# A change to a kernel

A Trainium2 kernel in raw Bass. Each change is traced through the code before it is run; then its result is given, and at the end why.

## The inputs

From the reference program:

~~~python
kernel_name = 'mk_prb_d1_jaxref_r8_7d6433'
~~~

The reference program's inputs, by name, type and shape:

~~~text
L0_attn_x: float32 [8, 512, 128]
L0_attn_W_Q: float32 [128, 128]
L0_attn_W_K: float32 [128, 128]
L0_attn_W_V: float32 [128, 128]
L0_attn_W_O: float32 [128, 128]
L0_ffn_Wg: float32 [8, 128]
L0_ffn_W1: float32 [8, 352, 128]
L0_ffn_W2: float32 [8, 128, 352]
L0_ffn_W3: float32 [8, 352, 128]
~~~

## The kernel

This version passes the check below. Parts that the changes do not touch are left out, as marked.

~~~python
from contextlib import ExitStack
import concourse.bass as bass
from concourse import mybir
F32 = mybir.dt.float32
BF16 = mybir.dt.bfloat16
I32 = mybir.dt.int32
ALU = mybir.AluOpType
ACT = mybir.ActivationFunctionType
AX = mybir.AxisListType
P = 128
B, L, D = 8, 512, 128
H, HD = 16, 8
NT = L // P
TILES = B * NT
E, HID, TOPK = 8, 352, 2
EPS = 1e-5
G = 4
GROUPS = H // G
STEPS = GROUPS * NT
PAIRS = H // 2
TERMS = 6
ROWS = 2 * TERMS * HD
MROWS = 2 * 3
RUNS = [(0, 3, 0), (3, 2, 1), (5, 1, 2)]
CHUNKS = -(-HID // P)
LAST = HID - (CHUNKS - 1) * P
XT = (TOPK * TILES * P + E * (P - 1)) // P
UNROLL = 8
XT += -XT % UNROLL
# ... lines 30 to 45 stand in the diff
        return 0 <= GROUPS * b + rel < GROUPS * B
    if kind == "count":
        return b == ROUTE
    return 0 <= b + rel < B
FIRST_BANK = {"xnT": 7, "v0": 0, "v1": 1, "q": 2, "qrot": 3, "k": 4, "krot": 5}
SHARES = [(0, NT), (NT, 2 * NT), (2 * NT, TILES)]
IDENTITY = 3
CONSTANTS = IDENTITY + 16
def place_of(h):
    return h % 2 * PAIRS + h // 2
ORDER = {}
for _b in range(-2, B + 1):
    for _u in USES:
        if active(_b, _u):
            ORDER[(_b, _u[2], _u[3])] = len(ORDER)
def at(base, slope, d):
    return base + slope * d if not isinstance(d, int) else base + slope * d
def block_kernel(nc, x, w_q, w_k, w_v, w_o, w_g, w1, w2, w3, cos_t, sin_t, own_head, out):
    with ExitStack() as ctx:
        def sb(name, shape, dt=F32):
            return ctx.enter_context(nc.sbuf_tensor(name, shape, dt))
        def sem(name):
            return ctx.enter_context(nc.semaphore(name))
        ps = ctx.enter_context(nc.psum_tensor("ps", [P, 8, 512], F32))
        ps_s = ps[:, 0:2, :]
        ps_m = ps[:, 2:6, :]
        ps_ctx = ps[:, 6, :]
        ps_misc = ps[:, 7, :]
        x_sb = sb("x_sb", [P, TILES, D])
        rows = sb("rows", [P, TILES, ROW])
        logits = sb("logits", [P, E, TILES])
        wqT, wkT = sb("wqT", [P, D]), sb("wkT", [P, D])
        wqr, wkr = sb("wqr", [P, D]), sb("wkr", [P, D])
        wvg = sb("wvg", [P, D + E])
        woT = sb("woT", [P, D])
        cos_sb, sin_sb = sb("cos_sb", [P, L]), sb("sin_sb", [P, L])
        ident = sb("ident", [P, P])
        ident_bf = sb("ident_bf", [P, P], BF16)
        w1_sb = sb("w1_sb", [P, E, HID])
        w3_sb = sb("w3_sb", [P, E, HID])
        w2_sb = sb("w2_sb", [P, E, CHUNKS, D])
# ... lines 87 to 90 left out
        xnT = sb("xnT", [P, L])
# ... lines 92 to 106 left out
        ctxnT = sb("ctxnT", [P, L])
        r_e, r_s, r_eq = sb("r_e", [P, E, TILES]), sb("r_s", [P, E, TILES]), sb("r_eq", [P, E, TILES])
        r_first, r_second = sb("r_first", [P, E, TILES]), sb("r_second", [P, E, TILES])
        r_top = sb("r_top", [P, 2, TILES])
# ... lines 111 to 114 left out
        r_cum = sb("r_cum", [P, E, TILES])
        r_zero = sb("r_zero", [P, E * TILES])
        cum_e = sb("cum_e", [P, E + 1])
        n_e, tl_e, tinc_e, off_e = (sb(n, [P, E]) for n in ("n_e", "tl_e", "tinc_e", "off_e"))
        r_cmp = sb("r_cmp", [P, E, TILES])
        ex_cmp = sb("ex_cmp", [1, XT, E - 1])
        ex_f = sb("ex_f", [1, XT])
        ex_i = sb("ex_i", [1, XT], I32)
        slot_f, slot = sb("slot_f", [P, 2, TILES]), sb("slot", [P, 2, TILES], I32)
        io_i = sb("io_i", [P, XT], I32)
        io_e = sb("io_e", [P, E])
        io_n = sb("io_n", [P, TILES])
        io_x = sb("io_x", [P, XT])
        dest = sb("dest", [P, TILES], I32)
        before = sb("before", [P, P], BF16)
        ones_bf = sb("ones_bf", [P, P], BF16)
        blank = sb("blank", [P, BLANKS, ROW])
        xt = [sb(f"xt{i}", [P, ROW]) for i in range(4)]
        xT = [xn[:, i, :] for i in range(4)]
# ... lines 134 to 136 left out
        hidT = [flat[:, 2 * HID + CHUNKS * P * i:2 * HID + CHUNKS * P * (i + 1)].rearrange("p (c n) -> p c n", n=P)
                for i in range(2)]
        y_sb = [v_stage[:, i, :] for i in range(4)]
        y_to = [sb(f"y_to{i}", [P, 1], I32) for i in range(UNROLL)]
        y_in = [a[:].rearrange("p k (t d) -> p k t d", t=NT) for a in (rope_a, rope_b)]
        slots = nc.dram_tensor("slots", (XT * P, ROW), F32).ap()
        results = nc.dram_tensor("results", ((2 * TILES + BLANKS) * P, D), F32).ap()
        terms = nc.dram_tensor("terms", (2, 2, TERMS, HD * H, L), BF16).ap()
        x_first, x_rest, w_loaded, ffn_w_loaded = sem("x_first"), sem("x_rest"), sem("w_loaded"), sem("ffn_w_loaded")
        consts = sem("consts")
        zeros_made, own_loaded = sem("zeros_made"), sem("own_loaded")
        rot_made = sem("rot_made")
        scores_made, probs_made = sem("scores_made"), sem("probs_made")
        pv_done, ctx_copied = sem("pv_done"), sem("ctx_copied")
        max_scores, max_found = sem("max_scores"), sem("max_found")
        max_split, max_rows = sem("max_split"), sem("max_rows")
        misc_filled, misc_emptied = sem("misc_filled"), sem("misc_emptied")
        xn_made, v_placed, q_split, k_split = sem("xn_made"), sem("v_placed"), sem("q_split"), sem("k_split")
        q_written, k_written, stacks_loaded = sem("q_written"), sem("k_written"), sem("stacks_loaded")
        rows_kept = sem("rows_kept")
# ... lines 157 to 163 stand in the diff
        xT_made, xT_copied = sem("xT_made"), sem("xT_copied")
        gate_done, up_done = sem("gate_done"), sem("up_done")
        gate_made, hid_made = sem("gate_made"), sem("hid_made")
        hT_made, hidT_copied, y_made, y_copied = sem("hT_made"), sem("hidT_copied"), sem("y_made"), sem("y_copied")
        y_loaded = [sem(f"y_loaded{i}") for i in range(2)]
        combined = sem("combined")
        stored = sem("stored")
        block = ctx.enter_context(nc.Block())
        x_dram = x.rearrange("b (t p) d -> b p t d", p=P)
# ... lines 173 to 178 left out
        def use_no(b, kind, rel, d):
            return at(ORDER[(b, kind, rel)], PER_BATCH, d)
        def bank(b, kind):
            return ps[:, FIRST_BANK[kind] if b < 0 and kind in FIRST_BANK else 7, :]
        def uses(b, s, slot):
            if b == -1:
                when = [(7, "A") if u[2] in FIRST_BANK else u[:2] for u in USES]
            else:
                when = [u[:2] for u in USES]
            return [u for u, w in zip(USES, when) if w == (s, slot) and active(b, u)]
        def pipeline(eng, step, experts):
            for b in (-2, -1):
                for s in range(STEPS):
# ... lines 192 to 194 left out
            with eng.Fori(0, (ROUTE - 1) // 2) as it:
                for u in (0, 1):
                    for s in range(5, STEPS):
# ... lines 198 to 200 left out
            for b in range(ROUTE - 1, B):
                for s in range(5 if b == ROUTE - 1 else 0, STEPS):
                    step(b, s, 0)
                    if (b, s) == (B - 1, EXPERTS_AT):
# ... lines 205 to 215 left out
        def peeled(j, d, n):
            return isinstance(d, int) and j < n
        @block.sync
        def _(sp):
# ... lines 220 to 236 left out
            def load_stacks(b, d):
                if b >= 2:
                    wait(sp, scores_made, at(4 * STEPS * (b - 1), 4 * STEPS, d))
# ... lines 240 to 246 left out
            def step(b, s, d):
# ... lines 248 to 264 left out
                for u in USES:
                    if u[0] == s and u[2] == "maxT" and active(b, u):
                        grp, n = GROUPS * b + u[3], use_no(b, "maxT", u[3], d)
                        wait(sp, misc_emptied, n + 1)
# ... lines 269 to 272 left out
                if (b, s) == (B - 1, EXPERTS_AT + 1):
                    for r in range(4):
                        wait(sp, y_sent[r], 16 * XT // 4)
# ... lines 276 to 296 left out
            def experts():
                wait(sp, second_sent, 16 * TILES)
                def tile(j, d):
                    if not peeled(j, d, 4):
                        wait(sp, xT_copied, d + (j - 3))
                    sp.dma_start(xt[j % 4][:], slots[bass.ds((d + j) * P, P), :]).then_inc(
# ... lines 303 to 305 left out
            wait(sp, misc_emptied, len(ORDER))
# ... lines 307 to 310 left out
        def _(pe):
            pe.wait_ge(w_loaded, 7 * 16)
            pe.wait_ge(consts, IDENTITY)
            def shared(b, u, d):
# ... lines 315 to 319 left out
                if b < 0 and kind in FIRST_BANK and kind != "xnT":
                    pe.wait_ge(misc_emptied, ORDER[(b, "xnT", 2)] + 1)
                elif ORDER[(b, kind, rel)] > 0:
                    pe.wait_ge(misc_emptied, n)
                if kind == "maxT":
                    pe.wait_ge(max_split, at(GROUPS * b + rel + 1, GROUPS, d))
                    dst = misc.bitcast(BF16)
                    for qb in range(NT):
                        last = nc.tensor.transpose(dst[0:3 * G, qb * P:(qb + 1) * P],
                                                   msplit[:, qb].rearrange("p g t -> p (g t)"), ident_bf[:])
                elif kind == "ctxT":
                    pe.wait_ge(ctx_copied, at(GROUPS * b + rel + 1, GROUPS, d))
                    for qb in range(NT):
                        last = nc.tensor.transpose(misc[:, qb * P:(qb + 1) * P],
                                                   ctx_sb[:, qb * P:(qb + 1) * P], ident[:])
                elif kind == "ctxnT":
                    for qb in range(NT):
                        last = nc.tensor.transpose(misc[:, qb * P:(qb + 1) * P], ctxn[:, qb, :], ident[:])
                elif kind == "out":
                    for qb in range(NT):
                        last = nc.tensor.matmul(misc[:, qb * P:(qb + 1) * P], ctxnT[:, qb * P:(qb + 1) * P],
                                                woT[:], start=True, stop=True)
                elif kind == "xnT":
                    pe.wait_ge(xn_made, at(b + rel + 1, 1, d))
                    for t in range(NT):
                        last = nc.tensor.transpose(misc[:, t * P:(t + 1) * P], xn[:, t, :], ident[:])
                elif kind == "count":
                    pe.wait_ge(r_chosen, 1)
                    m = r_mask[:].rearrange("p e t -> p (e t)")
                    nc.tensor.matmul(misc[:, 0:E * TILES], before[:], m, start=True, stop=True)
                    last = nc.tensor.matmul(misc[:, E * TILES:2 * E * TILES], ones_bf[:], m, start=True, stop=True)
                elif kind in ("v0", "v1"):
                    t0 = 2 * int(kind[1])
                    for t in (0, 1):
                        last = nc.tensor.matmul(misc[:, t * (D + E):(t + 1) * (D + E)],
                                                xnT[:, (t0 + t) * P:(t0 + t + 1) * P], wvg[:], start=True, stop=True)
                else:
                    w = {"q": wqT, "qrot": wqr, "k": wkT, "krot": wkr}[kind]
                    last = nc.tensor.matmul(misc[:], w[:], xnT[:], start=True, stop=True)
                last.then_inc(misc_filled, 1)
            def step(b, s, d):
# ... lines 361 to 367 left out
                if live and kb == 0:
                    pe.wait_ge(max_rows, at(32 * (GROUPS * b + g + 1), 32 * GROUPS, d))
                if find and s % (2 * NT) == 0 and mg == 0:
                    pe.wait_ge(stacks_loaded, at(64 * (grp // GROUPS + 1), 64, d))
                if (b, s) == (-1, 8):
                    pe.wait_ge(misc_emptied, ORDER[(b, "krot", 2)] + 1)
                def score(j):
# ... lines 375 to 377 left out
                    if n >= 2:
                        pe.wait_ge(probs_made, at(n - 1, 4 * STEPS, d))
# ... lines 380 to 383 left out
                def maxima(half):
# ... lines 385 to 387 left out
                    m = 2 * (NT * grp + kb) + half
                    if m >= 2:
                        pe.wait_ge(max_found, at(m - 1, 2 * STEPS, d))
                    for qb in (2 * half, 2 * half + 1):
                        last = nc.tensor.matmul(ps_m[:, qb, :], q_st[mb][0:ROWS, h // 2, qb * P:(qb + 1) * P],
                                                k_st[mb][0:ROWS, place_of(h), :], start=True, stop=True)
                    last.then_inc(max_scores, 1)
# ... lines 395 to 397 left out
                for u in uses(b, s, "A"):
# ... lines 399 to 402 left out
                n = STEPS * b + s - 1
                if 0 <= n < STEPS * B:
                    pb, ps_ = (b if s else b - 1) % 2, (s - 1) % STEPS
                    pg, pk = ps_ // NT, ps_ % NT
                    pe.wait_ge(probs_made, at(4 * (n + 1), 4 * STEPS, d))
                    if pk == 0 and n >= NT:
                        pe.wait_ge(ctx_copied, at(n // NT, GROUPS, d))
                    if pk == 0 and pg == 0:
                        pe.wait_ge(v_placed, at(n // STEPS + 1, 1, d))
                    for j in range(G):
                        last = nc.tensor.matmul(ps_ctx[32 * j:32 * j + 32, :], v_st[pb][:, pk, G * pg + j, :],
                                                probs[:, 4 * (ps_ % 2) + j, :], start=(pk == 0), stop=(pk == NT - 1))
                    last.then_inc(pv_done, 1)
                for u in uses(b, s, "B"):
# ... lines 417 to 423 stand in the diff
                pe.wait_ge(ctx_copied, GROUPS * (B - 1) + 2)
                def expert_of(j, d):
                    ap = ex_i[0:1, j:j + 1] if isinstance(d, int) else ex_i[0:1, bass.ds(d + j, 1)]
                    return pe.value_load(ap, min_val=0, max_val=E - 1)
                def turn(j, d):
                    pe.wait_ge(xt_loaded[j % 4], at(16 * (j // 4 + 1), 4, d))
                    if not peeled(j, d, 2):
                        pe.wait_ge(xT_copied, d + (j - 1))
                    nc.tensor.transpose(ps[:, 5 + 2 * (j % 2), 0:P], xt[j % 4][:, 0:D], ident[:]).then_inc(xT_made, 1)
                def up(j, e, k):
                    nc.tensor.matmul(ps[:, 2 * (j % 2) + k, 0:HID], xT[j % 4],
                                     (w1_sb, w3_sb)[k][:, bass.ds(e, 1), :].rearrange("p a n -> p (a n)"),
                                     start=True, stop=True).then_inc((gate_done, up_done)[k], 1)
                def turn_hidden(j, d):
                    pe.wait_ge(hid_made, d + (j + 1))
                    if not peeled(j, d, 1):
                        pe.wait_ge(hidT_copied, d + j)
                    for c in range(CHUNKS):
                        m = P if c < CHUNKS - 1 else LAST
                        last = nc.tensor.transpose(ps[0:m, 4, c * P:(c + 1) * P], hid[j % 2][:, c * P:c * P + m],
                                                   ident[:])
                    last.then_inc(hT_made, 1)
                def down(j, d):
                    e = expert[j] if j in expert else expert_of(j, d)
                    pe.wait_ge(hidT_copied, d + (j + 1))
                    if not peeled(j, d, 1):
                        pe.wait_ge(y_copied, d + j)
                    for c in range(CHUNKS):
                        m = P if c < CHUNKS - 1 else LAST
                        last = nc.tensor.matmul(ps[:, 6, 0:D], hidT[j % 2][0:m, c, :],
                                                w2_sb[0:m, bass.ds(e, 1), c, :].rearrange("p a n -> p (a n)"),
                                                start=(c == 0), stop=(c == CHUNKS - 1))
                    last.then_inc(y_made, 1)
                expert = {}
                def tile(j, d):
                    if j % UNROLL == 0:
                        expert.clear()
                        expert[j] = expert_of(j, d)
                    e = expert[j]
                    pe.wait_ge(xT_copied, d + (j + 1))
                    if not peeled(j, d, 2):
# ... lines 465 to 469 left out
                    if not peeled(j, d, 2):
                        down(j - 2, d)
                    if not (isinstance(d, int) and j >= XT - 2):
                        turn(j + 2, d)
                    if not peeled(j, d, 1):
# ... lines 475 to 478 left out
                down(XT - 2, 0)
                turn_hidden(XT - 1, 0)
                down(XT - 1, 0)
                pe.wait_ge(y_copied, XT)
            pipeline(pe, step, experts)
        @block.scalar
        def _(act):
            def shared(b, u, d):
                kind, rel = u[2], u[3]
                if kind not in ("maxT", "ctxnT", "xnT", "v0", "v1"):
# ... lines 489 to 492 left out
                if kind == "maxT":
                    if GROUPS * b + rel >= 1:
                        act.wait_ge(max_rows, at(32 * (GROUPS * b + rel), 32 * GROUPS, d))
                    nc.scalar.copy(mrow[:], misc.bitcast(BF16)[0:3 * G, 0:L]).then_inc(misc_emptied, 1)
                elif kind == "ctxnT":
                    nc.scalar.copy(ctxnT[:], misc[:]).then_inc(misc_emptied, 1)
                elif kind == "xnT":
                    nc.scalar.copy(xnT[:], misc[:]).then_inc(misc_emptied, 1)
                else:
                    t0 = 2 * int(kind[1])
                    if kind == "v0" and b + rel >= 1:
                        act.wait_ge(v_placed, at(b + rel, 1, d))
                    both = misc[:, 0:2 * (D + E)].rearrange("p (t n) -> p t n", t=2)
                    nc.scalar.copy(v_stage[:, t0:t0 + 2, :], both[:, :, 0:D])
                    nc.scalar.copy(logits[:, :, bass.ds(at(NT * (b + rel) + t0, NT, d), 2)],
                                   both[:, :, D:D + E].rearrange("p t e -> p e t")).then_inc(misc_emptied, 1)
            def step(b, s, d):
# ... lines 510 to 512 left out
                def exps(j0, j1):
                    for j in range(j0, j1):
                        n = 4 * (STEPS * b + s) + j
                        if j % 4 == 0 and n >= 8:
                            act.wait_ge(pv_done, at(n // 4 - 1, STEPS, d))
                        act.wait_ge(scores_made, at(n + 1, 4 * STEPS, d))
                        nc.scalar.activation(probs[:, n % 8, :], ps_s[:, j % 2, :], ACT.Exp,
                                             scale=float(HD) ** -0.5).then_inc(probs_made, 1)
                if live:
                    exps(0, 1)
                for u in uses(b, s - 1, "B"):
                    shared(b, u, d)
                n = STEPS * b + s - 1
                if n >= NT and n % NT == 0 and n // NT <= GROUPS * B and (b, s) != (B - 1, EXPERTS_AT + 1):
                    copy_context(n // NT - 1, b, d)
                if live:
                    exps(1, 4)
                for u in uses(b, s, "A"):
                    shared(b, u, d)
                if b < 0 and s == 7:
# ... lines 533 to 539 stand in the diff
                t0, t1 = SHARES[no]
                act.wait_ge(var_made, no + 1)
                nc.scalar.activation(root[:, t0:t1], var[:, t0:t1], ACT.Sqrt).then_inc(root_made, 1)
            def copy_context(grp, b, d):
                act.wait_ge(pv_done, at(NT * (grp + 1), STEPS, d))
                if grp >= 1:
                    act.wait_ge(misc_filled, ctx_use(grp - 1, b, d) + 1)
                nc.scalar.copy(ctx_sb[:], ps_ctx[:]).then_inc(ctx_copied, 1)
            def ctx_use(grp, b, d):
                for (bb, kind, rel), n in ORDER.items():
                    if kind == "ctxT" and GROUPS * bb + rel == grp:
                        return at(n, PER_BATCH, d)
            def experts():
                def tile(j, d):
                    act.wait_ge(gate_done, d + (j + 1))
                    if not peeled(j, d, 2):
                        act.wait_ge(hid_made, d + (j - 1))
                    nc.scalar.activation(gate[j % 2], ps[:, 2 * (j % 2), 0:HID], ACT.Silu).then_inc(gate_made, 1)
                    if not peeled(j, d, 1):
                        back(j - 1, d)
                def back(j, d):
                    act.wait_ge(hT_made, d + (j + 1))
                    if not peeled(j, d, 2):
                        act.wait_ge(y_made, d + (j - 1))
                    nc.scalar.copy(hidT[j % 2][:, 0:CHUNKS - 1, :],
                                   ps[:, 4, 0:(CHUNKS - 1) * P].rearrange("p (c n) -> p c n", n=P))
                    nc.scalar.copy(hidT[j % 2][0:LAST, CHUNKS - 1, :],
                                   ps[0:LAST, 4, (CHUNKS - 1) * P:CHUNKS * P]).then_inc(hidT_copied, 1)
                expert_loop(act, tile)
                back(XT - 1, 0)
            pipeline(act, step, experts)
        @block.vector
        def _(dve):
            count = [0]
            def link(ins, per=None):
# ... lines 575 to 584 left out
            def statistics(no):
                t0, t1 = SHARES[no]
                base = 4 * no
                for t in range(t0, t1):
                    last = nc.vector.bn_stats(stats[:, t, :], x_sb[:, t, :])
                link(last)
                dve.wait_ge(dve_seq, base + 1)
                for t in range(t0, t1):
                    last = nc.vector.bn_aggr(mv[:, t, :], stats[:, t, :])
                link(last)
                dve.wait_ge(dve_seq, base + 2)
                nc.vector.tensor_scalar(var[:, t0:t1], mv[:, t0:t1, 1], EPS, None, ALU.add).then_inc(var_made, 1)
# ... lines 597 to 603 left out
                nc.vector.tensor_scalar(root[:, t0:t1], root[:, t0:t1], 0.5, None, ALU.mult).then_inc(stat_seq, 1)
# ... lines 605 to 607 left out
            def rotated_weights():
                dve.wait_ge(w_loaded, 7 * 16)
                for src, dst in ((wqT, wqr), (wkT, wkr)):
                    s2, d2 = (a[:].rearrange("p (n two h) -> p n two h", two=2, h=PAIRS) for a in (src, dst))
                    nc.vector.tensor_scalar(d2[:, :, 0, :], s2[:, :, 1, :], -1.0, None, ALU.mult)
                    last = nc.vector.tensor_copy(d2[:, :, 1, :], s2[:, :, 0, :])
                last.then_inc(rot_made, 1)
            def layer_norm(b, d):
# ... lines 616 to 621 left out
                if b + 2 >= 1:
                    dve.wait_ge(misc_filled, use_no(b - 1, "xnT", 2, d) + 1)
                    dve.wait_ge(rows_kept, at(b + 2, 1, d))
                for t in range(NT):
                    nt = bass.ds(at(NT * (b + 2) + t, NT, d), 1)
                    last = nc.vector.tensor_scalar(xn[:, t, :], x_sb[:, nt, :].rearrange("p a n -> p (a n)"),
                                                   mv[:, nt, 0], rstd[:, nt], ALU.subtract, ALU.mult)
                last.then_inc(xn_made, 1)
                if b == -2:
                    rotated_weights()
            def split(qk):
# ... lines 633 to 637 left out
                nc.vector.tensor_tensor(parts[:, qk, 2, :], rs, parts[:, qk, 1, :], ALU.subtract).then_inc(
                    (q_split, k_split)[qk], 1)
            def shared(b, u, d):
                kind, rel = u[2], u[3]
                if kind in ("maxT", "ctxnT", "xnT", "v0", "v1"):
# ... lines 643 to 645 left out
                if kind == "ctxT":
                    g = (GROUPS + rel) % GROUPS
# ... lines 648 to 650 left out
                    nc.vector.tensor_tensor(
                        ctxn[:, :, g * G * HD:(g + 1) * G * HD].rearrange("p q (j c) -> p q j c", j=G),
                        t4[:, :, :, 0:HD], ctx_r[:].rearrange("p q (j one) -> p q j one", one=1).to_broadcast(
                            [P, NT, G, HD]), ALU.mult).then_inc(misc_emptied, 1)
                elif kind == "out":
# ... lines 656 to 658 left out
                    nc.vector.tensor_tensor(sl, ps_misc.rearrange("p (t n) -> p t n", t=NT), sl,
                                            ALU.add).then_inc(misc_emptied, 1)
                elif kind == "count":
                    place()
                else:
# ... lines 664 to 666 left out
                    nc.vector.tensor_tensor(dst, bank(b, kind), (cos_sb if kind in "qk" else sin_sb)[:],
                                            ALU.mult).then_inc(misc_emptied, 1)
                    if b == -2 and kind in ("qrot", "krot"):
                        dve.wait_ge(misc_emptied, ORDER[(-2, kind, 2)] + 1)
                        split(0 if kind == "qrot" else 1)
            def step(b, s, d):
                g, kb = s // NT, s % NT
                grp = GROUPS * b + g + 2
                def reduce(half):
                    m = 2 * (NT * grp + kb) + half
                    dve.wait_ge(max_scores, at(m + 1, 2 * STEPS, d))
                    nc.vector.tensor_reduce(negm[:, g % 2, 2 * half:2 * half + 2, kb],
                                            ps_m[:, 2 * half:2 * half + 2, :], axis=AX.X, op=ALU.max,
                                            negate=True).then_inc(max_found, 1)
                if 0 <= grp < GROUPS * B:
# ... lines 682 to 688 stand in the diff
                for u in uses(b, s, "A"):
                    shared(b, u, d)
                if 0 <= grp < GROUPS * B:
# ... lines 692 to 707 stand in the diff
            chain = [0]
            def then(ins):
                chain[0] += 1
                ins.then_inc(r_seq, 1)
                dve.wait_ge(r_seq, chain[0])
            def by_tile(a):
                return a.rearrange("p e t -> p t e")
            def over_e(a, n=E):
                return a.rearrange("p (one t) -> p one t", one=1).to_broadcast([P, n, TILES])
            def over_t(a):
                return a.rearrange("p (e one) -> p e one", one=1).to_broadcast([P, E, TILES])
            def shift_logits():
                dve.wait_ge(misc_emptied, ORDER[(ROUTE, "v1", 2)] + 1)
                then(nc.vector.tensor_reduce(r_sum[:], by_tile(logits[:]), axis=AX.X, op=ALU.max))
                nc.vector.tensor_tensor(r_s[:], logits[:], over_e(r_sum[:]), ALU.subtract).then_inc(r_shift, 1)
            def scores():
                dve.wait_ge(r_exp, 1)
# ... lines 725 to 737 stand in the diff
                    then(nc.vector.scalar_tensor_tensor(r_s[:], r_first[:], -4.0, r_s[:], op0=ALU.mult, op1=ALU.add))
                else:
                    nc.vector.tensor_tensor(r_mask[:], r_first[:], r_second[:], ALU.add).then_inc(r_chosen, 1)
            def place():
                total = ps_misc[:, E * TILES:2 * E * TILES]
                flat = r_cum[:].rearrange("p e t -> p (e t)")
                then(nc.vector.tensor_tensor_scan(flat, total, r_zero[:], 0.0, ALU.add, ALU.add))
# ... lines 745 to 770 stand in the diff
                for k in (0, 1):
                    then(nc.vector.tensor_tensor(r_w[:, k, :], r_top[:, k, :], r_sum[:], ALU.mult))
            def combine(c):
                dve.wait_ge(y_loaded[c % 2], 32 * (c // 2 + 1))
                dve.wait_ge(misc_emptied, ORDER[(B - 1, "out", -1)] + 1)
                for k in (0, 1):
                    for t in range(NT):
                        sl = x_sb[:, NT * c + t, :]
                        last = nc.vector.scalar_tensor_tensor(sl, y_in[c % 2][:, k, t, :],
                                                              r_w[:, k, NT * c + t:NT * c + t + 1], sl,
                                                              op0=ALU.mult, op1=ALU.add)
                    if k == 0:
                        then(last)
                last.then_inc(combined, 1)
            def experts():
                def copy_xT(j, d):
                    dve.wait_ge(xT_made, d + (j + 1))
                    if not peeled(j, d, UNROLL):
                        dve.wait_ge(y_sent[j % 4], at(16 * (j // 4 - 1), 4, d))
                    nc.vector.tensor_copy(y_to[j % UNROLL][:], xt[j % 4][:, D:D + 1].bitcast(I32))
                    if not peeled(j, d, 4):
                        dve.wait_ge(up_done, d + (j - 3))
                    nc.vector.tensor_copy(xT[j % 4], ps[:, 5 + 2 * (j % 2), 0:P]).then_inc(xT_copied, 1)
                def copy_y(j, d):
                    dve.wait_ge(y_made, d + (j + 1))
                    if not peeled(j, d, 4):
                        dve.wait_ge(y_sent[j % 4], at(16 * (j // 4), 4, d))
                    nc.vector.tensor_copy(y_sb[j % 4], ps[:, 6, 0:D]).then_inc(y_copied, 1)
                def tile(j, d):
                    dve.wait_ge(gate_made, d + (j + 1))
                    dve.wait_ge(up_done, d + (j + 1))
                    if not peeled(j, d, 2):
                        dve.wait_ge(hT_made, d + (j - 1))
                    nc.vector.tensor_tensor(hid[j % 2], gate[j % 2], ps[:, 2 * (j % 2) + 1, 0:HID],
                                            ALU.mult).then_inc(hid_made, 1)
                    if not peeled(j, d, 2):
                        copy_y(j - 2, d)
                    if not (isinstance(d, int) and j >= XT - 2):
                        copy_xT(j + 2, d)
                copy_xT(0, 0)
                copy_xT(1, 0)
                expert_loop(dve, tile)
                copy_y(XT - 2, 0)
                copy_y(XT - 1, 0)
            nc.vector.memset(r_zero[:], 0.0)
            nc.vector.memset(ones_bf[:], 1.0)
            then(nc.vector.memset(cum_e[:, 0:1], 0.0))
            pipeline(dve, step, experts)
        @block.gpsimd
        def _(pool):
            made = [0]
            def then(ins):
                made[0] += 1
                ins.then_inc(consts, 1)
                pool.wait_ge(consts, made[0])
            then(nc.gpsimd.memset(ident[:], 0.0))
            then(nc.gpsimd.affine_select(out=ident[:], in_=ident[:], compare_op=ALU.not_equal, fill=1.0, base=0,
                                         pattern=[[-1, P]], channel_multiplier=1))
            then(nc.gpsimd.tensor_copy(ident_bf[:], ident[:]))
            assert made[0] == IDENTITY
            nc.gpsimd.memset(k_st[1][0:ROWS].bitcast(F32), 0.0).then_inc(zeros_made, 1)
            def more_constants():
# ... lines 833 to 837 left out
                then(nc.gpsimd.affine_select(out=before[:], in_=before[:], compare_op=ALU.is_gt, fill=0.0, base=0,
                                             pattern=[[1, P]], channel_multiplier=-1))
                for n, base, step_, dst in ((E, -E, 1, io_e), (TILES, 0, P, io_n), (XT, 0, 1, io_x)):
# ... lines 841 to 843 left out
                then(nc.gpsimd.tensor_copy(rows[:, :, D].bitcast(I32), dest[:]))
                then(nc.gpsimd.memset(blank[:], 0.0))
                then(nc.gpsimd.iota(blank[:, :, D].bitcast(I32), pattern=[[P, BLANKS]], base=2 * TILES * P,
# ... lines 847 to 850 left out
            for bb in range(-2, B + 1):
                for ss in range(STEPS):
                    if ss % NT == 0 and 0 <= GROUPS * bb + ss // NT + 1 < GROUPS * B:
# ... lines 854 to 858 left out
            PER = GROUPS * M_LINKS + 2 * S_LINKS
# ... lines 860 to 862 left out
            def step(b, s, d):
                g, kb = s // NT, s % NT
                grp = GROUPS * b + g + 1
                if kb == 0 and 0 <= grp < GROUPS * B:
                    base = seq_at[("m", b, s)]
                    wait(pool, max_found, at(2 * NT * (grp + 1), 2 * STEPS, d))
                    if grp >= 1:
                        bb, rel = (b, g) if g else (b - 1, GROUPS)
                        wait(pool, misc_filled, use_no(bb, "maxT", rel, d) + 1)
                    src = negm[:, (g + 1) % 2]
                    link(nc.gpsimd.tensor_copy(msplit[:, :, :, 0], src), base, 1, d)
                    link(nc.gpsimd.tensor_tensor(mrest[:], src, msplit[:, :, :, 0], ALU.subtract), base, 2, d)
                    link(nc.gpsimd.tensor_copy(msplit[:, :, :, 1], mrest[:]), base, 3, d)
                    nc.gpsimd.tensor_tensor(msplit[:, :, :, 2], mrest[:], msplit[:, :, :, 1],
                                            ALU.subtract).then_inc(max_split, 1)
                if s == 1 and 0 <= b + 1 < B:
                    wait(pool, misc_emptied, use_no(b - 1, "krot" if b <= 0 else "v1", 2, d) + 1)
                    if b >= 1:
                        wait(pool, pv_done, at(STEPS * b, STEPS, d))
                    last = None
                    for t in range(NT):
# ... lines 884 to 895 stand in the diff
                    for qk, kind in ((0, "qrot"), (1, "krot")):
                        wait(pool, (q_written, k_written)[qk], at(len(RUNS) * 16 * (b + 2), len(RUNS) * 16, d))
                        wait(pool, misc_emptied, use_no(b, "krot" if b == -1 else kind, 2, d) + 1)
                        a, r = rope_a[:, qk, :], rest[:, qk, :]
                        link(nc.gpsimd.tensor_tensor(a, a, rope_b[:, qk, :], ALU.add), base, 1, d)
                        link(nc.gpsimd.tensor_copy(parts[:, qk, 0, :], a), base, 2, d)
                        link(nc.gpsimd.tensor_tensor(r, a, parts[:, qk, 0, :], ALU.subtract), base, 3, d)
                        link(nc.gpsimd.tensor_copy(parts[:, qk, 1, :], r), base, 4, d)
                        nc.gpsimd.tensor_tensor(parts[:, qk, 2, :], r, parts[:, qk, 1, :], ALU.subtract).then_inc(
                            (q_split, k_split)[qk], 1)
                        base += S_LINKS
# ... lines 907 to 917 stand in the diff
                        pool.wait_ge(first_sent, 16 * TILES)
                        nc.gpsimd.iota(rows[:, :, D].bitcast(I32), pattern=[[P, TILES]], base=TILES * P,
                                       channel_multiplier=1).then_inc(dest_moved, 1)
                        pool.wait_ge(dest_moved, 1)
                    nc.gpsimd.indirect_dma_start(
                        out=slots, out_offset=bass.IndirectOffsetOnAxis(ap=slot[:, k, t:t + 1], axis=0),
                        in_=rows[:, t, :], in_offset=None).then_inc((first_sent, second_sent)[k], 16)
            def experts():
                def tile(j, d):
                    wait(pool, y_copied, d + (j + 1))
                    nc.gpsimd.indirect_dma_start(
                        out=results, out_offset=bass.IndirectOffsetOnAxis(ap=y_to[j % UNROLL][:], axis=0),
                        in_=y_sb[j % 4], in_offset=None).then_inc(y_sent[j % 4], 16)
# ... lines 931 to 933 left out
def kernel(L0_attn_x, L0_attn_W_Q, L0_attn_W_K, L0_attn_W_V, L0_attn_W_O, L0_ffn_Wg, L0_ffn_W1, L0_ffn_W2, L0_ffn_W3):
# ... lines 935 to 939 left out
    cos_t, sin_t = (np.tile(np.repeat(f(angle), 2 * PAIRS, axis=0), (2, 1)).astype(np.float32)
# ... lines 941 to 946 left out
    def by_dimension(w):
        return lay(np.asarray(w).reshape(PAIRS, 2, HD, D), 3, 1, 2, 0).reshape(D, D)
# ... lines 949 to 954 left out
    out = nc.dram_tensor("out", (B, L, D), F32, kind="ExternalOutput").ap()
# ... lines 956 to 958 left out
~~~

## The check

Each version is built for the chip and then run in the instruction-level simulator with its race detector on. The run must end, and the outputs must be finite and agree with the reference within bounds. A version can fail by a data race, a semaphore race, a deadlock, NaN or inf, wrong values, a read of memory that it has not written, or a refusal by the build. The simulator fills memory that was never written with NaN and refuses most reads of bytes that still belong to an earlier tile. The race detector takes semaphore waits and drains, with what follows from them, as order. Queue order serves between TensorE's matmuls and transposes, except in the row-tile case below; on another engine it does not order a compute instruction's write after an earlier compute instruction's read, whatever the distance. It also counts as data races, when nothing orders them, two engines on one PSUM bank and 32-partition quadrant, reads included; two matmuls from different row tiles of one tiling mode into one bank and quadrant; and two Pool instructions in which different Q7 cores both read or both write the same 16 partitions, the cores being counted from each operand's start partition. A wait on an engine's compute instruction covers its earlier compute instructions. Most reads of SBUF or PSUM bytes last written under another tensor's name are refused, padding included.

## Change 1, to the kernel above

~~~diff
--- before.py
+++ after.py
@@ -30,16 +30,17 @@
 BLANKS = 6
 ROW = D + 1
 USES = [
-    (1, "A", "maxT", 1), (2, "A", "ctxT", -1), (3, "A", "ctxnT", -1), (4, "A", "out", -1),
-    (5, "A", "maxT", 2), (6, "A", "ctxT", 0), (7, "A", "xnT", 2),
-    (8, "A", "v0", 2), (8, "B", "v1", 2), (9, "A", "maxT", 3), (10, "A", "ctxT", 1), (10, "B", "q", 2),
-    (11, "A", "qrot", 2), (11, "B", "k", 2), (12, "A", "krot", 2), (13, "A", "maxT", 4), (14, "A", "ctxT", 2),
+    (1, "A", "maxT", 1), (1, "B", "xnT", 2), (2, "A", "ctxT", -1), (3, "A", "ctxnT", -1), (3, "B", "v0", 2),
+    (4, "A", "out", -1), (4, "B", "v1", 2), (5, "A", "maxT", 2), (6, "A", "ctxT", 0), (9, "A", "maxT", 3),
+    (10, "A", "ctxT", 1), (10, "B", "q", 2), (11, "A", "qrot", 2), (11, "B", "k", 2), (12, "A", "krot", 2),
+    (13, "A", "maxT", 4), (14, "A", "ctxT", 2),
 ]
 PER_BATCH = len(USES)
 ROUTE = B - 3
-USES.append((15, "A", "count", 0))
-SENDS = 24
-EXPERTS_AT = 8
+USES.append((14, "B", "count", 0))
+ROUTED_AT = STEPS + 2
+PER_STEP = 3
+EXPERTS_AT = 9
 def active(b, use):
     _, _, kind, rel = use
     if kind in ("maxT", "ctxT"):
@@ -157,7 +158,8 @@
         dve_seq, pool_seq, stat_seq, r_seq = sem("dve_seq"), sem("pool_seq"), sem("stat_seq"), sem("r_seq")
         var_made, root_made = sem("var_made"), sem("root_made")
         slots_blank = sem("slots_blank")
-        r_shift, r_exp, r_chosen, routed = sem("r_shift"), sem("r_exp"), sem("r_chosen"), sem("routed")
+        r_shift, r_exp, r_chosen = sem("r_shift"), sem("r_exp"), sem("r_chosen")
+        slots_known, experts_known = sem("slots_known"), sem("experts_known")
         first_sent, second_sent, dest_moved = sem("first_sent"), sem("second_sent"), sem("dest_moved")
         xt_loaded = [sem(f"xt_loaded{i}") for i in range(4)]
         y_sent = [sem(f"y_sent{i}") for i in range(4)]
@@ -417,7 +419,7 @@
                     shared(b, u, d)
             def experts():
                 pe.wait_ge(ffn_w_loaded, (2 + CHUNKS) * E * 16)
-                pe.wait_ge(routed, 1)
+                pe.wait_ge(experts_known, 1)
                 pe.wait_ge(misc_emptied, ORDER[(B - 1, "ctxT", 0)] + 1)
                 pe.wait_ge(probs_made, 4 * (STEPS * (B - 1) + EXPERTS_AT + 1))
                 pe.wait_ge(max_found, 2 * STEPS * B)
@@ -533,7 +535,7 @@
                     deviations(b + 3)
                 if (b, s) == (B - 1, EXPERTS_AT):
                     copy_context(GROUPS * b + 1, b, d)
-                if (b, s) == (ROUTE, 11):
+                if (b, s) == (ROUTE, 6):
                     act.wait_ge(r_shift, 1)
                     nc.scalar.activation(r_e[:], r_s[:], ACT.Exp).then_inc(r_exp, 1)
             def deviations(no):
@@ -682,7 +684,7 @@
                     if kb == 0 and grp >= 2:
                         dve.wait_ge(max_split, at(grp - 1, GROUPS, d))
                     reduce(0)
-                if s == 5 and 0 <= b + 2 < B and b != -1:
+                if s == 0 and 0 <= b + 2 < B and b != -1:
                     layer_norm(b, d)
                 if (b, s) == (-2, 6):
                     layer_norm(-1, 0)
@@ -692,16 +694,19 @@
                     reduce(1)
                 if (b, s) == (-1, 7):
                     statistics(2)
-                if (b, s) == (ROUTE, 10):
+                r = STEPS * (b - ROUTE) + s
+                if r == 5:
                     shift_logits()
-                if (b, s) == (ROUTE, 12):
+                if r == 7:
                     scores()
-                if b == ROUTE and s in (13, 14):
-                    choose(s - 13)
+                if 8 <= r < 12:
+                    choose((r - 8) // 2, (r - 8) % 2)
                 for u in uses(b, s, "B"):
                     shared(b, u, d)
-                if (b, s) == (ROUTE + 1, 0):
-                    place_rows()
+                if ROUTED_AT - 4 < r <= ROUTED_AT:
+                    find_slots(r - ROUTED_AT + 3)
+                if r == ROUTED_AT + 4:
+                    weigh()
                 c = STEPS * (b - B + 1) + s - EXPERTS_AT - 2
                 if 0 <= c < B:
                     combine(c)
@@ -725,13 +730,14 @@
                 then(nc.vector.tensor_reduce(r_sum[:], by_tile(r_e[:]), axis=AX.X, op=ALU.add))
                 then(nc.vector.reciprocal(r_sum[:], r_sum[:]))
                 then(nc.vector.tensor_tensor(r_s[:], r_e[:], over_e(r_sum[:]), ALU.mult))
-            def choose(k):
-                if k == 0:
+            def choose(k, half):
+                one_hot = (r_first, r_second)[k]
+                if half == 0:
                     dve.wait_ge(consts, CONSTANTS)
-                one_hot = (r_first, r_second)[k]
-                then(nc.vector.tensor_reduce(r_top[:, k, :], by_tile(r_s[:]), axis=AX.X, op=ALU.max))
-                then(nc.vector.tensor_tensor(r_eq[:], r_s[:], over_e(r_top[:, k, :]), ALU.is_equal))
-                then(nc.vector.tensor_tensor(r_eq[:], r_eq[:], over_t(io_e[:]), ALU.mult))
+                    then(nc.vector.tensor_reduce(r_top[:, k, :], by_tile(r_s[:]), axis=AX.X, op=ALU.max))
+                    then(nc.vector.tensor_tensor(r_eq[:], r_s[:], over_e(r_top[:, k, :]), ALU.is_equal))
+                    then(nc.vector.tensor_tensor(r_eq[:], r_eq[:], over_t(io_e[:]), ALU.mult))
+                    return
                 then(nc.vector.tensor_reduce(r_at[:], by_tile(r_eq[:]), axis=AX.X, op=ALU.min))
                 then(nc.vector.tensor_tensor(one_hot[:], over_t(io_e[:]), over_e(r_at[:]), ALU.is_equal))
                 if k == 0:
@@ -745,26 +751,32 @@
                 then(nc.vector.tensor_copy(cum_e[:, 1:E + 1], r_cum[:, :, TILES - 1]))
                 then(nc.vector.tensor_tensor(flat, flat, total, ALU.subtract))
                 nc.vector.tensor_tensor(flat, flat, ps_misc[:, 0:E * TILES], ALU.add).then_inc(misc_emptied, 1)
-            def place_rows():
-                then(nc.vector.tensor_tensor(n_e[:], cum_e[:, 1:E + 1], cum_e[:, 0:E], ALU.subtract))
-                then(nc.vector.tensor_tensor(r_cmp[:], over_t(n_e[:]), over_e(io_n[:]), ALU.is_gt))
-                then(nc.vector.tensor_reduce(tl_e[:], r_cmp[:], axis=AX.X, op=ALU.add))
-                then(nc.vector.tensor_tensor_scan(tinc_e[:], tl_e[:], r_zero[:, 0:E], 0.0, ALU.add, ALU.add))
-                then(nc.vector.tensor_tensor(off_e[:], tinc_e[:], tl_e[:], ALU.subtract))
-                then(nc.vector.scalar_tensor_tensor(off_e[:], off_e[:], float(P), cum_e[:, 0:E], op0=ALU.mult,
-                                                    op1=ALU.subtract))
-                dve.wait_ge(misc_emptied, ORDER[(ROUTE, "count", 0)] + 1)
-                then(nc.vector.tensor_tensor(r_cum[:], r_cum[:], over_t(off_e[:]), ALU.add))
-                for k, one_hot in ((0, r_first), (1, r_second)):
-                    then(nc.vector.tensor_tensor(r_cmp[:], one_hot[:], r_cum[:], ALU.mult))
-                    then(nc.vector.tensor_reduce(slot_f[:, k, :], by_tile(r_cmp[:]), axis=AX.X, op=ALU.add))
-                then(nc.vector.tensor_copy(slot[:], slot_f[:]))
-                then(nc.vector.tensor_tensor(
-                    ex_cmp[:], io_x[0:1, :].rearrange("p (x one) -> p x one", one=1).to_broadcast([1, XT, E - 1]),
-                    tinc_e[0:1, 0:E - 1].rearrange("p (one e) -> p one e", one=1).to_broadcast([1, XT, E - 1]),
-                    ALU.is_ge))
-                then(nc.vector.tensor_reduce(ex_f[:], ex_cmp[:], axis=AX.X, op=ALU.add))
-                nc.vector.tensor_copy(ex_i[:], ex_f[:]).then_inc(routed, 1)
+            def find_slots(share):
+                if share == 0:
+                    then(nc.vector.tensor_tensor(n_e[:], cum_e[:, 1:E + 1], cum_e[:, 0:E], ALU.subtract))
+                    then(nc.vector.tensor_tensor(r_cmp[:], over_t(n_e[:]), over_e(io_n[:]), ALU.is_gt))
+                    then(nc.vector.tensor_reduce(tl_e[:], r_cmp[:], axis=AX.X, op=ALU.add))
+                    then(nc.vector.tensor_tensor_scan(tinc_e[:], tl_e[:], r_zero[:, 0:E], 0.0, ALU.add, ALU.add))
+                if share == 1:
+                    then(nc.vector.tensor_tensor(off_e[:], tinc_e[:], tl_e[:], ALU.subtract))
+                    then(nc.vector.scalar_tensor_tensor(off_e[:], off_e[:], float(P), cum_e[:, 0:E], op0=ALU.mult,
+                                                        op1=ALU.subtract))
+                    dve.wait_ge(misc_emptied, ORDER[(ROUTE, "count", 0)] + 1)
+                    then(nc.vector.tensor_tensor(r_cum[:], r_cum[:], over_t(off_e[:]), ALU.add))
+                    then(nc.vector.tensor_tensor(r_cmp[:], r_first[:], r_cum[:], ALU.mult))
+                if share == 2:
+                    then(nc.vector.tensor_reduce(slot_f[:, 0, :], by_tile(r_cmp[:]), axis=AX.X, op=ALU.add))
+                    then(nc.vector.tensor_tensor(r_cmp[:], r_second[:], r_cum[:], ALU.mult))
+                    then(nc.vector.tensor_reduce(slot_f[:, 1, :], by_tile(r_cmp[:]), axis=AX.X, op=ALU.add))
+                    nc.vector.tensor_copy(slot[:], slot_f[:]).then_inc(slots_known, 1)
+                if share == 3:
+                    then(nc.vector.tensor_tensor(
+                        ex_cmp[:], io_x[0:1, :].rearrange("p (x one) -> p x one", one=1).to_broadcast([1, XT, E - 1]),
+                        tinc_e[0:1, 0:E - 1].rearrange("p (one e) -> p one e", one=1).to_broadcast([1, XT, E - 1]),
+                        ALU.is_ge))
+                    then(nc.vector.tensor_reduce(ex_f[:], ex_cmp[:], axis=AX.X, op=ALU.add))
+                    nc.vector.tensor_copy(ex_i[:], ex_f[:]).then_inc(experts_known, 1)
+            def weigh():
                 then(nc.vector.tensor_tensor(r_sum[:], r_top[:, 0, :], r_top[:, 1, :], ALU.add))
                 then(nc.vector.tensor_scalar(r_sum[:], r_sum[:], 1e-20, None, ALU.add))
                 then(nc.vector.reciprocal(r_sum[:], r_sum[:]))
@@ -884,12 +896,12 @@
                         last = nc.gpsimd.tensor_copy(v_st[(b + 1) % 2][:, t, :, 0:HD],
                                                      v_stage[:, t, :].rearrange("p (h c) -> p h c", h=H))
                     last.then_inc(v_placed, 1)
-                if s == 8 and 0 <= b + 2 < B:
+                if s == (2 if b >= 0 else 8) and 0 <= b + 2 < B:
                     wait(pool, xn_made, at(b + 3, 1, d))
                     nc.gpsimd.tensor_copy(rows[:, bass.ds(at(NT * (b + 2), NT, d), NT), 0:D],
                                           xn[:]).then_inc(rows_kept, 1)
-                i = STEPS * (b - ROUTE - 1) + s - 1
-                if 0 <= i < SENDS:
+                i = STEPS * (b - ROUTE) + s - ROUTED_AT
+                if 0 <= i * PER_STEP < 2 * TILES:
                     send(i)
                 if s == (12 if b >= 0 else 9) and 1 <= b + 2 < B:
                     base = seq_at[("s", b)]
@@ -907,11 +919,10 @@
                 if (b, s) == (-2, 12):
                     more_constants()
             def send(i):
-                per = -(-2 * TILES // SENDS)
-                for n in range(i * per, min((i + 1) * per, 2 * TILES)):
+                for n in range(i * PER_STEP, min((i + 1) * PER_STEP, 2 * TILES)):
                     k, t = n // TILES, n % TILES
                     if n == 0:
-                        pool.wait_ge(routed, 1)
+                        pool.wait_ge(slots_known, 1)
                         pool.wait_ge(slots_blank, 16 * (XT // BLANKS))
                         pool.wait_ge(rows_kept, B)
                     if n == TILES:
~~~

### Trace

1. Hunks in order.
 - USES moves xnT to (1,B), v0 to (3,B) and v1 to (4,B). "count" goes to (14,B). ROUTED_AT = 18, PER_STEP = 3, EXPERTS_AT goes from 8 to 9.
 - Semaphore `routed` splits into `slots_known` and `experts_known`.
 - PE `experts` waits on `experts_known`.
 - ACT does the router Exp at (ROUTE, 6).
 - DVE: `layer_norm` at s == 0; the router pieces are keyed by r; `choose` is halved; `place_rows` becomes `find_slots` 0..3 plus `weigh`.
 - Pool: rows copy at s == 2 for b >= 0; `send` starts at r = 18, three per step.

2. Numbering of misc uses. USES has 17 entries before "count", so PER_BATCH stays 17. Let S be batch 0's first number. Batch 0 lacks ctxT -1, ctxnT and out, so it has 14: maxT1 S, xnT S+1, v0 S+2, v1 S+3, maxT2 S+4. Batch 1: maxT1 S+14, xnT S+15, ctxT S+16, ctxnT S+17, v0 S+18, out S+19, v1 S+20, maxT2 S+21. The step for xnT from batch 0 to 1 is 14, not 17. Does a looped wait go wrong by that? `layer_norm` traced with b = 1 waits on `use_no(b - 1, "xnT", 2, d) + 1`. At d = 2 this gives S+36, while xnT of batch 2 is number S+32, needing S+33. The longer wait covers v0 of batch 2 (number S+35), which PE issues at (2,3), before DVE reaches (3,0). It is too strong but can be met. v1 and everything later differ by exactly 17, so Pool's `"v1"` wait and ACT's v1 at traced (0,5) are exact.

3. xn and rows. `layer_norm(b)` waits `rows_kept` at b+2. For b = 0 that is 2, from Pool's (-2,8) and (-1,8). For b = 1 it is 3, from (0,2), which itself waits `xn_made` 3 from DVE (0,0). For b = 5 it is 7, from (4,2). No cycle. PE's xnT at (b,1,B) waits `xn_made` b+3, set at DVE (b,0).

4. v_stage. v0 of batch b+2 is copied by ACT at step 4, behind `act.wait_ge(v_placed, at(b + rel, 1, d))`, i.e. b+2. Pool reaches b+2 at (b,1), after `pv_done` 16b, issued by PE at (b,0). This one is ordered.

5. B uses followed by A uses. PE at 2A needs xnT emptied; ACT empties it in step 2 after `exps(0, 1)`. The old 8B to 9A pair had that form. Whether PE's first score is issued before its A uses lies in lines left out. ACT's `deviations(0)`, needed by the earlier first `layer_norm`, is also in lines left out; nothing is claimed from it.

6. Router. DVE at r = 5 waits v1 of batch 5 emptied (ACT step 5). ACT at (5,6) waits `r_shift`, and DVE at (5,7) waits `r_exp`. `choose` runs at r = 8..11, with `r_chosen` at r = 11 before count at (5,14). `place` ends with `misc_emptied`. `find_slots` runs at r = 15..18, each dependent operation through `then`. `slot` is published by `slots_known` at r = 17, before Pool's first send at r = 18. `ex_i` is published by `experts_known` at r = 18. `weigh` at r = 22 precedes the combines.

7. Sends. i = 0..21 gives 66 places capped at 64. n = 32 falls in i = 10, after n = 30 and 31 were issued, so `first_sent` 512 can be reached. i = 21 is r = 39, step (7,7), before the experts. `rows_kept` 8 is set at (5,2).

8. EXPERTS_AT = 9. `experts()` runs beside step (7,9), and the combine index shows steps continuing afterwards (c = 0 at s = 11). Which context copies does ACT make there? In the natural place n = STEPS*7 + 9 - 1 = 120. Then `n % NT == 0` holds, n // NT = 30 <= 32, and the exclusion is `(b, s) != (B - 1, EXPERTS_AT + 1)`, now (7,10). So (7,9) is not excluded, and `copy_context(29)` runs, raising `ctx_copied` to 30. Later in the same step, `if (b, s) == (B - 1, EXPERTS_AT): copy_context(GROUPS * b + 1, b, d)` runs `copy_context(29)` again, raising it to 31. With the old value 8, the explicit copy ran at (7,8) and the natural one at (7,9) was excluded; the pair relied on 8.

9. What does PE do at (7,9)? n = 120, pg = 2, pk = 0. Its waits are `probs_made` 484 (step 8's exps), `ctx_copied` at 120//4 = 30, and no new v wait. The first copy meets 30. PE then writes `ps_ctx[32*j:...]`, bank 6 in all four quadrants, with start=True. ACT's second copy reads `ps_ctx[:]`, all of bank 6. Its waits are `pv_done` 4*30 = 120, reached by the PV for n = 119 at PE step (7,8), and `misc_filled` for ctxT of group 28 (6A).

10. Does anything else order them? Between the two copies ACT does exps 1..3 of step 9 and maxT 3. Those wait on `scores_made` and on maxT's `misc_filled`; PE issues maxT as an A use, ahead of the PV. None waits for `pv_done` 121. In the other direction PE needs `ctx_copied` 31 and asks for 30. So TensorE writes bank 6 while ScalarE may read it. The Trainium skill's PSUM page says two engines in one bank and quadrant collide, and that the hardware does not arbitrate. The second copy also rewrites `ctx_sb`, against ctxT rel 1 at (7,10), which asks only for `ctx_copied` 30.

11. The same move has a further effect. `down` in the experts writes `ps[:, 6, 0:D]` with start=True after the PV for n = 120 has begun group 30 in bank 6. The PV for n = 121, start=False, continues on that bank. The Trainium skill's PSUM page says the first matmul of a group clears the bits of the whole bank for the written quadrants. Group 30's first partial sum is therefore lost even if the race is harmless: wrong values for part of batch 7.

12. Ranking. The earlier moves of xnT, v0, v1 and the router hold on the printed lines. The double `copy_context(29)` against PE's PV for n = 120 has no ordering wait on any schedule and is met before the clobbered sum reaches an output. The forecast is a data race on PSUM bank 6 at step (7,9), with wrong values behind it.

Verdict before the run: it fails with a data race (chance of passing: 4 in 100).

### Result

The version failed with a data race.

~~~text
PsumBankConflict: PSUM bank conflict (core 0): Activation READ(ps) and the earlier PE WRITE(ps) both use PSUM bank 6, partitions 0-31, and nothing orders them: the earlier instruction is PE instruction #1879 and engine Activation is only synchronized with PE instructions through #1878.
Prior Instruction I-3377 :  PE Matmult wait:S[ctx_copied]>=30 out=[dt.float32@ps_set+3072:[[4096, 32], [1, 512]]] in=[dt.float32@probs_set:[[4096, 128], [1, 512]], dt.float32@v_st1_set+256:[[2048, 128], [1, 32]]] start_tensor_calc=True stop_tensor_calc=False tile_size=(128, 32) tile_position=(0, 0) 
Current Instruction I-6302 : ACT TensorCopy wait:S[misc_filled]>=131 out=[dt.float32@ctx_sb_set:[[512, 128], [1, 512]]] in=[dt.float32@ps_set+3072:[[4096, 128], [1, 512]]]  update:S[ctx_copied]++1
~~~

## Trying a fix

Steps 8 to 10 found it: I-3377 (#1879) is the PV for n = 120, admitted by `ctx_copied` 30; I-6302, waiting `misc_filled` 131, is the repeated `copy_context(29)`, synchronized through #1878. Setting `EXPERTS_AT` to 9 is the fault, since `experts()` needs the group boundary at step 8.

~~~diff
--- before.py
+++ after.py
@@ -41,5 +41,5 @@
 ROUTED_AT = STEPS + 2
 PER_STEP = 3
-EXPERTS_AT = 9
+EXPERTS_AT = 8
 def active(b, use):
     _, _, kind, rel = use
~~~

At 8, the explicit copy of group 29 runs at (7,8) and the natural one at (7,9) is excluded. Group 30 and maxT 3 start after the experts, so banks 6 and 7 are free for them. The last send, at (7,7), still precedes the experts, and `weigh` precedes the combines. The remaining risk is that the first run stopped before the expert phase, so a fault there or in left-out lines could still show; the unchanged sequence makes this unlikely. Chance of passing: 92 in 100.

The patched version passed the check.

The pass confirms that `EXPERTS_AT` = 8 removes the reported conflict, in the simulator only, as the patched version was not run on a chip. It cures the fault and adds no wait. It gives up one part of the change: the later start of the experts. `pe.wait_ge(misc_emptied, ORDER[(B - 1, "ctxT", 0)] + 1)` covers the uses of bank 7 only up to step 8, since maxT 3 follows at (7,9).

## Why change 1 failed

The deciding rule, from the check and the Trainium skill's PSUM page, is that two engines may not use one bank and quadrant unordered. With 8, the exclusion at (7,9) left a single copy of group 29, for which PE's next PV waited. The page says colliding reads mostly return wrong data, so on a chip the second copy could put wrong values in `ctx_sb` if the two accesses overlapped. Without any overlap, a second copy that came after the PV would put group 30's first partial sum in place of group 29's context.

The trace in hindsight. The forecast of the trace was right, and steps 8 to 10 decided it. The last sentence of step 10 does not make a second race, though: with `experts()` called after step (7,9), PE waits there for `hidT_copied`, which ACT raises after its second copy, so ctxT rel 1 at (7,10) reads `ctx_sb` after the rewrite.

Step 11's second fault, `down` starting in bank 6 over group 30's open sum, was not shown by a run. In the patched version group 30 opens after the experts.

Steps 5 and 8 rested partly on left-out lines: the score order, the deviations and the place where `experts` is called.

To carry over. When a constant that places a phase inside a pipeline moves, evaluate every special case keyed to it at the new value, including its exclusions. Check which PSUM accumulation groups and shared-bank uses are still open at that point.
